# A change to a kernel

A Trainium2 kernel in raw Bass. Each change is traced through the code before it is run; then its result is given, and at the end why.

## The inputs

From the reference program:

~~~python
kernel_name = 'mk_audio_tower_d1_tok_audfeat1024_r4_b6c59b'
~~~

The reference program's inputs, by name, type and shape:

~~~text
x: float32 [8, 750, 256]
L0_attn_bind_key: float32 [256]
L0_attn_unbind_key: float32 [256]
L0_attn_gate: float32 [1]
L0_attn_decay: float32 []
L0_ffn_integration_weight: float32 [256]
L0_ffn_mu: float32 [256]
L0_ffn_router_w1: float32 [256, 64]
L0_ffn_router_b1: float32 [64]
L0_ffn_router_w2: float32 [64, 8]
L0_ffn_router_b2: float32 [8]
L0_ffn_halt_w1: float32 [256, 64]
L0_ffn_halt_b1: float32 [64]
L0_ffn_halt_w2: float32 [64, 1]
L0_ffn_halt_b2: float32 [1]
L0_ffn_expert_w1: float32 [8, 512, 64]
L0_ffn_expert_b1: float32 [8, 64]
L0_ffn_expert_w2: float32 [8, 64, 768]
L0_ffn_expert_b2: float32 [8, 768]
L0_ffn_shared_w1: float32 [512, 64]
L0_ffn_shared_b1: float32 [64]
L0_ffn_shared_w2: float32 [64, 768]
L0_ffn_shared_b2: float32 [768]
L0_ffn_shared_weight: float32 []
L0_ffn_refine_w1: float32 [256, 512]
L0_ffn_refine_b1: float32 [512]
L0_ffn_refine_w2: float32 [512, 256]
L0_ffn_refine_b2: float32 [256]
~~~

## The kernel

This version passes the check below. Parts that the changes do not touch are left out, as marked.

~~~python
import concourse.bass as bass
from concourse import mybir
from contextlib import ExitStack
P = 128
BATCH, SEQ, D = 8, 750, 256
SEG, DIL = 256, 2
NS = -(-SEQ // SEG)
NT = BATCH * NS
TAIL = (SEQ - (NS - 1) * SEG + DIL - 1) // DIL
E, HID, REF = 8, 64, 512
KD = D // P
EC = E * HID // P
PC = EC - 1
ORDER = [1, 2, 3, 4, 5, 6, 0, 7]
REP, NREP = 36, 4
MR = (NREP - 1) * REP + E
BR = 3
LN_EPS = 1e-5
_KEPT = [[("ident", P), ("part", 6), ("decay", 1), ("gate", 1), ("sw", 1), ("b1r", 1),
          ("w2r", E), ("b2r", E), ("mu", D), ("iw", D), ("rb2", D), ("w2h", 1), ("b1e", EC), ("b1s", 1),
          ("rb1", REF // P), ("hb2", 1), ("w1r", KD * HID)],
         [("w1s", 2 * KD * P), ("w1e", 2 * KD * E * HID)],
         [("r1", KD * REF)]]
_STAGED = [[("bind", KD * D), ("unbind", KD * D)],
           [("expand", PC * P), ("ends", 2 * P), ("w2a", 3 * 3 * D), ("w2b", 3 * 3 * D)],
           [("r2", REF // P * D), ("w2e", PC * 3 * D)]]
_ALL = sum(_KEPT + _STAGED, [])
def _columns(groups):
    return sum(n for group in groups for _, n in group)
def _offsets():
    at, out = 0, {}
    for name, n in _ALL:
        out[name] = (at, n)
        at += n
    return out
OFF = _offsets()
NKEPT, NSTAGED = _columns(_KEPT), _columns(_STAGED)
TAN, RB = BR * BR * D, BR * D
NWORK = NS * (TAN + RB) + 2 * BR * D + 2 * BR * D + 2 * D
class Tile:
    def __init__(self, b, s, low=None):
        self.b, self.s = b, s
        self.n = b * NS + s
        self.low = self.n if low is None else low
    def at(self, k):
        q, s = divmod(self.s + k, NS)
        return Tile(self.b + q, s, self.low + k)
    def exists(self):
        return not isinstance(self.n, int) or 0 <= self.n < NT
def passed(eng, sem, tile, back=0, per=1, step=None):
    step = per if step is None else step
    if tile.low - back < 0:
        assert isinstance(tile.n, int)
        return
    eng.wait_ge(sem, (tile.n - back) * per + step)
PARTS = [slice(0, 2), slice(2, PC)]
ENDS = [slice(0, HID), slice(HID, P)]
def audio_layer(nc, x, params, out):
    fp32, f32r, bf16 = mybir.dt.float32, mybir.dt.float32r, mybir.dt.bfloat16
    u32 = mybir.dt.uint32
    ALU, ACT, AX = mybir.AluOpType, mybir.ActivationFunctionType, mybir.AxisListType
    ctx = ExitStack()
    with ctx:
        def sb(name, shape, dt=fp32):
            return ctx.enter_context(nc.sbuf_tensor(name, shape, dt))
        def ps(name, cols):
            return ctx.enter_context(nc.psum_tensor(name, [P, cols], fp32))
        def sem(name):
            return ctx.enter_context(nc.semaphore(name))
        par = sb("par", [P, NKEPT])
        work = sb("work", [P, NWORK])
        def pv(name, rows=P):
            a, n = OFF[name]
            return par[0:rows, a:a + n]
        def staged(name, rows=P):
            a, n = OFF[name]
            return work[0:rows, a - NKEPT:a - NKEPT + n]
# ... lines 78 to 86 left out
        SK = HID + 2
# ... lines 88 to 96 left out
        small = sb("small", [P, 8])
        half, hb2h, dcol, swc, omsw, ebuf = (small[:, i:i + 1] for i in range(6))
        eps_t = sb("eps_t", [P, 1])
        mhalf_t = sb("mhalf_t", [P, 1])
        ib = sb("ib", [P, D])
        tan = [work[:, s * TAN:(s + 1) * TAN].rearrange("p (a j d) -> p a j d", a=BR, j=BR)
               for s in range(NS)]
        w0 = NS * TAN
        rb = [work[:, w0 + s * RB:w0 + (s + 1) * RB].rearrange("p (j d) -> p j d", j=BR)
              for s in range(NS)]
        w0 += NS * RB
        pq = work[:, w0:w0 + 2 * BR * D].rearrange("p (j a d) -> p j a d", j=BR, a=2)
        w0 += 2 * BR * D
        ga = pq.rearrange("p j a d -> p (j a d)")[:, 0:BR * D].rearrange("p (j d) -> p j d", j=BR)
        gw = work[:, w0:w0 + BR * D].rearrange("p (j d) -> p j d", j=BR)
        w0 += BR * D
        sp2 = work[:, w0:w0 + BR * D].rearrange("p (j d) -> p j d", j=BR)
        w0 += BR * D
        acc = work[:, w0:w0 + 2 * D].rearrange("p (a d) -> p a d", a=2)
        assert w0 + 2 * D == NWORK
        spare = work[:, NSTAGED:NSTAGED + 3 * 3 * D]
        assert NSTAGED + 3 * 3 * D <= NWORK
        xa = [sb(f"xa{s}", [P, D]) for s in range(NS)]
# ... lines 120 to 171 left out
        u1 = sb("u1", [P, D])
        t1 = sb("t1", [P, D])
        t2 = sb("t2", [P, D])
        x2 = sb("x2", [P, D])
        x2T = sb("x2T", [P, KD, P])
        rg = sb("rg", [P, REF // P, P])
        rgp = [sb(f"rg_{w}", [P, REF // P, P], f32r) for w in ("hi", "lo")]
        yt = sb("yt", [P, D])
        y = [sb(f"y{s}", [P, D]) for s in range(NS)]
        ctl = [ps("ctl0", 1024), ps("ctl1", 1024)]
        refined = ctl[0][:, 3 * D:4 * D]
        pa = ps("pa", 512)
        pb = ps("pb", 512)
        cd = ps("cd", 1024)
        pc, pd = cd[:, 0:512], cd[:, 512:1024]
        pr = ps("pr", 512) if False else None
        par_in = [sem(f"par_in{i}") for i in range(len(_KEPT))]
        stage_in = [sem(f"stage_in{i}") for i in range(len(_STAGED))]
        x_in = [sem(f"x_in{s}") for s in range(NS)]
        y_out = [sem(f"y_out{s}") for s in range(NS)]
        pad_zero, set_dve, set_act, set_pe, set_pool = (
            sem(n) for n in ("pad_zero", "set_dve", "set_act", "set_pe", "set_pool"))
        dve_link = sem("dve_link")
        (xT_ps, score_ps, eT_ps, att_ps, xnT_ps, retr_ps, xfT_ps, rh_ps, lg_ps, mT_ps, me_ps, s1_ps, e1_ps,
         halt1_ps, u1_ps, x1T_ps, s2_ps, e2_ps, halt2_ps, u2_ps, x2T_ps, rl1_ps, rl2_ps) = (
            sem(n) for n in ("xT_ps score_ps eT_ps att_ps xnT_ps retr_ps xfT_ps rh_ps lg_ps mT_ps me_ps s1_ps "
                             "e1_ps halt1_ps u1_ps x1T_ps s2_ps e2_ps halt2_ps u2_ps x2T_ps rl1_ps rl2_ps").split())
        (xT_sb, ex_sb, eT_sb, xfT_sb, rh_sb, tw_sb, mT_sb, me_sb, s1_sb, e1_sb, th1_sb, u1_sb, x1T_sb, s2_sb,
         e2_sb, th2_sb, u2_sb, x2T_sb, rg_sb, ln1_sb, ln2_sb, gh1_sb, gh2_sb,
         rgh_sb) = (
            sem(n) for n in ("xT_sb ex_sb eT_sb xfT_sb rh_sb tw_sb mT_sb me_sb s1_sb e1_sb th1_sb u1_sb x1T_sb "
                             "s2_sb e2_sb th2_sb u2_sb x2T_sb rg_sb ln1_sb ln2_sb gh1_sb gh2_sb rgh_sb").split())
        (smax_v, mv1_v, xn_v, scan_v, mv2_v, xf_v, dif_v, mask_v, hm1_v, x1_v, hm2_v, abs1_v, abs2_v,
         x2_v, y_v, gl1_v, gl2_v, pq1_v, sl1_v, sl2_v, en1_v, en2_v) = (
            sem(n) for n in ("smax_v mv1_v xn_v scan_v mv2_v xf_v dif_v mask_v hm1_v x1_v hm2_v abs1_v "
                             "abs2_v x2_v y_v gl1_v gl2_v pq1_v sl1_v sl2_v en1_v en2_v").split())
        vpe1_g, rs1_g, hx_g, vpe2_g, rs2_g, u0_g, bs_g, base_g, hl1_g, hl2_g, u1_g, rgl_g = (
            sem(n) for n in "vpe1_g rs1_g hx_g vpe2_g rs2_g u0_g bs_g base_g hl1_g hl2_g u1_g rgl_g".split())
        block = ctx.enter_context(nc.Block())
        def pairs(tile, j, c):
            return mexp[tile.s][:, 0:2 * PC, :].rearrange("p (c j) m -> p j c m", j=2)[:, j, c, :]
        def run(slot):
            for t in range(-2, NT + 3):
                slot(Tile(t // NS, t % NS))
        @block.sync
        def _(sp):
            def load(groups, i, dst, first, done):
                a = _columns(groups[0:i])
                z = a + _columns(groups[i:i + 1])
                sp.dma_start(dst[:, a:z], params[:, first + a:first + z]).then_inc(done[i], 16)
            x_pairs = x.rearrange("(r two) d -> r (two d)", two=DIL)
            load(_STAGED, 0, work, NKEPT, stage_in)
            load(_KEPT, 0, par, 0, par_in)
            for s in range(2):
                sp.dma_start(xa[s][:, :], x_pairs[s * P:(s + 1) * P, 0:D]).then_inc(x_in[s], 16)
            load(_STAGED, 1, work, NKEPT, stage_in)
            load(_STAGED, 2, work, NKEPT, stage_in)
            load(_KEPT, 1, par, 0, par_in)
            load(_KEPT, 2, par, 0, par_in)
            sp.wait_ge(pad_zero, 1)
            def slot(t):
                z, o = t.at(3), t.at(-3)
                if z.exists() and z.low > 1:
                    rows = TAIL if z.s == NS - 1 else P
                    passed(sp, att_ps, z, back=NS)
                    src = x_pairs[bass.ds(z.b * (SEQ // DIL) + z.s * P, rows), 0:D]
                    sp.dma_start(xa[z.s][0:rows, :], src).then_inc(x_in[z.s], 16)
                if o.exists():
                    passed(sp, y_v, o)
                    sp.dma_start(out[bass.ds(o.n * P, P), :], y[o.s][:, :]).then_inc(y_out[o.s], 16)
            run(slot)
            for s in range(NS):
                sp.wait_ge(y_out[s], 16 * BATCH)
        @block.gpsimd
        def _(pool):
            TT = nc.gpsimd.tensor_tensor
# ... lines 248 to 252 left out
            pool.wait_ge(set_pool, 2)
            def mask_lo(tile, j, done, gl_v, read, back):
                passed(pool, gl_v, tile)
                passed(pool, me_sb, tile, per=2, step=j + 1)
                passed(pool, read, tile, back=back, per=BR, step=j + 2)
                for c in PARTS if j == 0 else [slice(0, PC)]:
                    TT(hm[1][:, j, c, :], gl[:, c, :], pairs(tile, j, c), ALU.mult).then_inc(done, 1)
            def slot(t):
                f, n, m, o = t.at(1), t.at(-1), t.at(-2), t.at(-3)
                if t.exists():
                    for j in range(2):
                        mask_lo(t, j, hl1_g, gl1_v, *((u2_ps, 2) if m.exists() else (u1_ps, 1)))
                if o.exists():
                    passed(pool, rgh_sb, o)
                    passed(pool, rl2_ps, o, back=1)
                    TT(rgp[1][:, :, :], rg[:, :, :], rgp[0][:, :, :].bitcast(fp32), ALU.subtract).then_inc(rgl_g, 1)
                if f.exists():
                    passed(pool, mv1_v, f)
                    TT(vpe1[:, :], mv1[:, 1:2], eps_t[:, :], ALU.add).then_inc(vpe1_g, 1)
                    passed(pool, vpe1_g, f)
                    TT(rs1[:, :], vpe1[:, :], mhalf_t[:, :], ALU.pow).then_inc(rs1_g, 1)
                    passed(pool, xn_v, f)
                    passed(pool, mv2_v, f, back=1)
                    TT(hx[:, :], h[:, :], xn[:, :], ALU.add).then_inc(hx_g, 1)
                if m.exists():
                    passed(pool, x1_v, m)
                    passed(pool, x2_v, m, back=1)
                    TT(u1[:, :], x1[m.s][:, :], pv("mu"), ALU.subtract).then_inc(u1_g, 1)
                if t.exists():
                    passed(pool, y_v, t, back=NS)
                    TT(base[t.s][:, :], h2[:, :], xf[t.s][:, :], ALU.add).then_inc(bs_g, 1)
                    passed(pool, bs_g, t)
                    TT(base[t.s][:, :], base[t.s][:, :], ib[:, :], ALU.add).then_inc(base_g, 1)
                if n.exists():
                    after = (u1_ps, -1) if t.exists() else (u2_ps, 1)
                    mask_lo(n, 0, hl2_g, gl2_v, *after)
                if f.exists():
                    passed(pool, mv2_v, f)
                    TT(vpe2[:, :], mv2[:, 1:2], eps_t[:, :], ALU.add).then_inc(vpe2_g, 1)
                    passed(pool, vpe2_g, f)
                    TT(rs2[:, :], vpe2[:, :], mhalf_t[:, :], ALU.pow).then_inc(rs2_g, 1)
                if n.exists():
                    mask_lo(n, 1, hl2_g, gl2_v, *after)
                if f.exists():
                    passed(pool, xf_v, f)
                    passed(pool, x1_v, f, back=NS)
                    TT(u0[f.s][:, :], xf[f.s][:, :], pv("mu"), ALU.subtract).then_inc(u0_g, 1)
                    if f.low == 0:
                        pool.wait_ge(stage_in[2], 16)
                        pool.wait_ge(set_act, 3)
                        for name, w in (("r2", r2), ("w2e", w2e)):
                            flat = [p[:, :, :].rearrange("p c m -> p (c m)") for p in w]
                            last = TT(flat[1], staged(name), flat[0].bitcast(fp32), ALU.subtract)
                        last.then_inc(set_pool, 1)
            run(slot)
        @block.tensor
        def _(pe):
# ... lines 310 to 316 left out
            pe.wait_ge(par_in[0], 16)
            def hidden(dst, rows, w, chunks, rhs, nk, done=None):
                for c in chunks:
                    for q in range(nk):
                        last = mm(dst[0:rows, c * P:(c + 1) * P], w[:, q, c, :], rhs[:, q, :],
                                  start=(q == 0), stop=(q == nk - 1))
                if done is not None:
                    last.then_inc(done, 1)
            def shared_control(dst, sa, sb, done, ncols):
                for a in range(0, ncols, 512):
                    z = min(ncols, a + 512)
                    mm(dst[:, a:z], sa[:, :], w2sa[:, a:z], start=True, stop=False)
                    last = mm(dst[:, a:z], sb[:, :], w2sb[:, a:z], start=False, stop=True)
                last.then_inc(done, 1)
            def expert_control(dst, j, tile, hi_v, end_v, lo_g, done, ncols):
                spans = [(a, min(ncols, a + 512)) for a in range(0, ncols, 512)]
                rows = MR if j == 0 else P
# ... lines 334 to 344 left out
                for a, z in spans:
                    for c in range(PC):
                        if j == 0 and a == 0 and c == PARTS[1].start:
                            passed(pe, lo_g, tile, per=3, step=2)
                        last = mm(dst[:, a:z], hm[1][:, j, c, :], w2e[0][:, c, a:z], start=False,
                                  stop=(c == PC - 1))
                last.then_inc(done, 1)
            def slot(t):
                z, f, n, m, o = t.at(2), t.at(1), t.at(-1), t.at(-2), t.at(-3)
# ... lines 354 to 552 left out
        def _(act):
            AF = nc.scalar.activation
            act.wait_ge(par_in[0], 16)
            AF(dcol, pv("decay"), ACT.Exp, scale=-1.0)
            AF(swc, pv("sw"), ACT.Exp, scale=-1.0).then_inc(set_act, 1)
            def constants():
                AF(identb[:, :], ident, ACT.Copy)
                act.wait_ge(stage_in[1], 16)
                AF(expandb[:, :, :].rearrange("p c m -> p (c m)"), staged("expand", E), ACT.Copy)
                AF(endsb[:, :, :].rearrange("p c m -> p (c m)"), staged("ends", E), ACT.Copy)
                AF(w2b[:, :, :].rearrange("p c m -> p (c m)"), staged("w2b"), ACT.Copy)
                AF(w2a[:, :, :].rearrange("p c m -> p (c m)"), staged("w2a"), ACT.Copy).then_inc(set_act, 1)
            def state(dst, cols, tile, ps_sem, done, read):
                passed(act, ps_sem, tile)
                passed(act, read, tile, back=1)
                AF(dst[:, :, :].rearrange("p k m -> p (k m)"), pc[:, 0:cols], ACT.Copy).then_inc(done, 1)
            def shared_units(tile, s_ps, s_sb, sh, sa, sb, halt_ps, sl_v):
                passed(act, s_ps, tile)
                passed(act, halt_ps, tile, back=1)
                passed(act, sl_v, tile, back=1)
                AF(sh[:, :], pb[:, 0:P], ACT.Gelu, bias=pv("b1s"))
                AF(sa[0:HID, :], pb[0:HID, 0:P], ACT.Gelu, bias=pv("b1s", HID))
                AF(sb[0:HID, :], pb[0:HID, 0:P], ACT.Gelu, bias=pv("b1s", HID)).then_inc(s_sb, 1)
            def expert_units(tile, e_ps, e_sb):
                passed(act, e_ps, tile)
                for c in range(EC):
                    a = OFF["b1e"][0] + c
                    last = AF(ge[:, c, :], pa[:, c * P:(c + 1) * P], ACT.Gelu, bias=par[:, a:a + 1])
                    if c % (EC // 2) == EC // 2 - 1:
                        last.then_inc(e_sb, 1)
            def hi_part(tile, e_sb, gh_sb):
                passed(act, e_sb, tile, per=2)
                AF(gh[:, :, :], ge[:, :, :], ACT.Copy).then_inc(gh_sb, 1)
            def unit(tile, j, done, ps_sem, ctl_t, kinds):
                passed(act, ps_sem, tile, per=BR, step=j + 1)
                AF(tan[tile.s][:, 0:kinds, j, :], ctl_t[:, 0:kinds * D].rearrange("p (a d) -> p a d", a=kinds),
                   ACT.Tanh, scale=0.5)
                AF(rb[tile.s][:, j, :], ctl_t[:, 0:D], ACT.Relu).then_inc(done, 1)
            def slot(t):
                z, f, n, m, o = t.at(2), t.at(1), t.at(-1), t.at(-2), t.at(-3)
                if t.exists():
                    passed(act, en2_v, t, back=NS, per=2)
                    passed(act, hl2_g, t, back=NS, per=3)
                    for i, (lo, hi) in enumerate(((0, 4), (4, 2 * PC + 1))):
                        passed(act, me_ps, t, per=2, step=i + 1)
                        AF(mexp[t.s][:, lo:hi, :].rearrange("p c m -> p (c m)"), cd[:, lo * P:hi * P],
                           ACT.Copy).then_inc(me_sb, 1)
                        if i == 0:
                            hi_part(t, e1_sb, gh1_sb)
                    passed(act, dif_v, t)
                    AF(tw[:, :], dif[:, :], ACT.Tanh, scale=0.5).then_inc(tw_sb, 1)
                    if t.low == 0:
                        act.wait_ge(set_dve, 2)
                        act.wait_ge(set_pool, 3)
                    passed(act, x2_v, t, back=NS)
                    unit(t, 0, u1_sb, u1_ps, ctl[0], 2)
                if f.exists():
                    passed(act, eT_ps, f)
                    passed(act, att_ps, f, back=1)
                    AF(eT[:, :], pc[:, 0:P], ACT.Copy).then_inc(eT_sb, 1)
                    if f.low == 0:
                        constants()
                if t.exists():
                    passed(act, halt1_ps, t)
                    AF(th1[:, t.s:t.s + 1], pb[:, 0:1], ACT.Tanh, scale=0.5, bias=hb2h).then_inc(th1_sb, 1)
                if o.exists():
                    passed(act, rl1_ps, o)
                    passed(act, rgl_g, o, back=1)
                    for c in range(REF // P):
                        a = OFF["rb1"][0] + c
                        last = AF(rg[:, c, :], ctl[1][:, 512 + c * P:512 + (c + 1) * P], ACT.Gelu,
                                  bias=par[:, a:a + 1])
                    last.then_inc(rg_sb, 1)
                    passed(act, rg_sb, o)
                    passed(act, rl2_ps, o, back=1)
                    AF(rgp[0][:, :, :], rg[:, :, :], ACT.Copy).then_inc(rgh_sb, 1)
                if t.exists():
                    unit(t, 1, u1_sb, u1_ps, ctl[1], 2)
                if t.exists():
                    unit(t, 2, u1_sb, u1_ps, ctl[0], 2)
                if n.exists():
                    state(x1T, 2 * D, n, x1T_ps, x1T_sb, e2_ps)
                if z.exists():
                    passed(act, xT_ps, z)
                    AF(xT[:, :, :].rearrange("p k m -> p (k m)"), pc[:, 0:D], ACT.Copy).then_inc(xT_sb, 1)
                if n.exists():
                    shared_units(n, s2_ps, s2_sb, sh2, sa2, sb2, halt2_ps, sl2_v)
                    if t.exists():
                        passed(act, hm1_v, t, per=3)
                        passed(act, gl1_v, t)
                    else:
                        passed(act, hm2_v, n, back=1, per=3)
                        passed(act, gl2_v, n, back=1)
                    expert_units(n, e2_ps, e2_sb)
                    hi_part(n, e2_sb, gh2_sb)
                    passed(act, pq1_v, n)
                    unit(n, 0, u2_sb, u2_ps, ctl[1], 3)
                nc.scalar.preload_act_table_set("natural_log_exp_and_others")
                if m.exists():
                    passed(act, abs2_v, m)
                    AF(tan[m.s][:, 0, :, :], tan[m.s][:, 0, :, :], ACT.Ln, scale=0.5, bias=half).then_inc(ln2_sb, 1)
                if t.exists():
                    passed(act, abs1_v, t)
                    AF(tan[t.s][:, 0, :, :], tan[t.s][:, 0, :, :], ACT.Ln, scale=0.5, bias=half).then_inc(ln1_sb, 1)
                if z.exists():
                    passed(act, smax_v, z)
                    passed(act, eT_ps, z, back=1)
                    AF(ex[:, :], sc[:, :], ACT.Exp, bias=nmx[:, z.s:z.s + 1],
                       accum_out=esum[:, z.s:z.s + 1]).then_inc(ex_sb, 1)
                nc.scalar.preload_act_table_set("gelu_and_others")
                if f.exists() and f.low == 0:
                    act.wait_ge(stage_in[2], 16)
                    AF(r2[0][:, :, :].rearrange("p c m -> p (c m)"), staged("r2"), ACT.Copy)
                    AF(w2e[0][:, :, :].rearrange("p c m -> p (c m)"), staged("w2e"), ACT.Copy).then_inc(set_act, 1)
                if n.exists():
                    passed(act, halt2_ps, n)
                    AF(th2[:, n.s:n.s + 1], pb[:, 0:1], ACT.Tanh, scale=0.5, bias=hb2h).then_inc(th2_sb, 1)
                    unit(n, 1, u2_sb, u2_ps, ctl[0], 3)
                if f.exists():
                    state(xfT, D, f, xfT_ps, xfT_sb, e1_ps)
                if f.exists():
                    passed(act, rh_ps, f)
                    AF(rh[:, :], pd[0:HID, 0:P], ACT.Gelu, bias=pv("b1r", HID)).then_inc(rh_sb, 1)
                if m.exists():
                    state(x2T, D, m, x2T_ps, x2T_sb, rl1_ps)
                if n.exists():
                    unit(n, 2, u2_sb, u2_ps, ctl[1], 3)
                if f.exists():
                    shared_units(f, s1_ps, s1_sb, sh1, sa1, sb1, halt1_ps, sl1_v)
                if f.exists():
                    passed(act, mT_ps, f)
                    passed(act, u2_ps, f, back=NS, per=BR)
                    AF(end[f.s][0:MR, :, 1, :], pc[0:MR, 0:2 * P].rearrange("p (j m) -> p j m", j=2), ACT.Copy)
                    AF(maskT[:, :, :].rearrange("p j m -> p (j m)"), pc[0:E, 0:2 * P], ACT.Copy).then_inc(mT_sb, 1)
                    if n.exists():
                        passed(act, hm2_v, n, per=3)
# ... lines 689 to 695 left out
        def _(dve):
            V = nc.vector
            links = [0]
            def link(ins):
                links[0] += 1
                ins.then_inc(dve_link, 1)
                dve.wait_ge(dve_link, links[0])
# ... lines 703 to 713 left out
            link(V.tensor_scalar(decays[:, :], decays[:, :], dcol, None, ALU.mult))
            link(V.tensor_scalar(swc, swc, 1.0, None, ALU.add))
            link(V.reciprocal(swc, swc))
            link(V.tensor_scalar(omsw, swc, -1.0, 1.0, ALU.mult, ALU.add))
            for s in range(NS):
                link(V.tensor_copy(w3[s][:, 0:1], swc))
            link(V.tensor_scalar(hb2h, pv("hb2"), 0.5, None, ALU.mult))
            for s in (sb1, sb2):
                V.tensor_copy(s[HID:SK, :], ones[HID:SK, :])
            dve.wait_ge(set_pe, 1)
            V.tensor_scalar(mix[:, :, :].rearrange("p k m -> p (k m)"), pa[:, :], pv("gate"), None,
                            ALU.mult).then_inc(set_dve, 1)
            part = [par[:, OFF["part"][0] + i:OFF["part"][0] + i + 1] for i in range(6)]
            def split_shared():
                dve.wait_ge(set_act, 2)
                low = spare.rearrange("p (k m) -> p k m", k=3)
                link(V.tensor_tensor(spare, staged("w2b"), w2b[:, :, :].rearrange("p k m -> p (k m)").bitcast(fp32),
                                     ALU.subtract))
                for k in range(3):
                    last = V.tensor_scalar(low[:, k, :], low[:, k, :], part[3 + k], None, ALU.mult)
                link(last)
                for k in range(3):
                    last = V.scalar_tensor_tensor(w2b[:, k, :], w2b[:, k, :].bitcast(fp32), part[k], low[:, k, :],
                                                  ALU.mult, ALU.add)
                last.then_inc(set_dve, 1)
            def shared_lo(tile, s_sb, sh, sa, done):
                passed(dve, s_sb, tile)
                V.tensor_tensor(sa[HID:P, :], sh[0:HID, :], sa[0:HID, :].bitcast(fp32), ALU.subtract).then_inc(done, 1)
            def magnitude(tile, u_sb, done):
                passed(dve, u_sb, tile, per=BR)
                bits = tan[tile.s][:, 0, :, :].bitcast(u32)
                V.tensor_scalar(bits, bits, 0x7FFFFFFF, None, ALU.bitwise_and).then_inc(done, 1)
            def mask_hi(tile, j, e_sb, done, read, back):
                passed(dve, read, tile, back=back, per=BR, step=j + 2)
                for i, c in enumerate(PARTS if j == 0 else [slice(0, PC)]):
                    passed(dve, me_sb, tile, per=2, step=i + j + 1)
                    passed(dve, e_sb, tile, per=2, step=i + j + 1)
                    ins = V.tensor_tensor(hm[0][:, j, c, :], ge[:, c, :], pairs(tile, j, c), ALU.mult)
                    if i + j == 0:
                        ins.then_inc(done, 1)
                r = ENDS[j]
                twice = [HID, 2, P]
                V.tensor_tensor(end[tile.s][r, j, :, :], ge[r, PC:EC, :].to_broadcast(twice),
                                mexp[tile.s][r, 2 * PC:2 * PC + 1, :].to_broadcast(twice), ALU.mult).then_inc(done, 1)
            def end_lo(tile, gl_v, done):
                passed(dve, gl_v, tile)
                for j in range(2):
                    r = ENDS[j]
                    V.tensor_tensor(end[tile.s][ENDS[1 - j], j, 0, :], gl[r, PC, :], mexp[tile.s][r, 2 * PC, :],
                                    ALU.mult).then_inc(done, 1)
            def part_lo(tile, gh_sb, gl_v, read, back):
                passed(dve, gh_sb, tile)
                passed(dve, read, tile, back=back, per=3)
                V.tensor_tensor(gl[:, :, :], ge[:, :, :], gh[:, :, :].bitcast(fp32), ALU.subtract).then_inc(gl_v, 1)
            def output(o):
                passed(dve, rl2_ps, o)
                link(V.tensor_tensor(yt[:, :], refined, pv("iw"), ALU.mult))
                passed(dve, base_g, o)
                if o.b > 0:
                    dve.wait_ge(y_out[o.s], 16 * o.b)
                V.tensor_tensor(y[o.s][:, :], yt[:, :], base[o.s][:, :], ALU.add).then_inc(y_v, 1)
            def slot(t):
                z, f, n, m, o = t.at(2), t.at(1), t.at(-1), t.at(-2), t.at(-3)
                if m.exists() and not n.exists():
                    magnitude(m, u2_sb, abs2_v)
                if t.exists():
                    last_ps, last_g, back = (u2_ps, hl2_g, 2) if m.exists() else (u1_ps, hl1_g, 1)
                    mask_hi(t, 0, e1_sb, hm1_v, last_ps, back)
                    part_lo(t, gh1_sb, gl1_v, last_g, back)
                    mask_hi(t, 1, e1_sb, hm1_v, last_ps, back)
                    end_lo(t, gl1_v, en1_v)
                if n.exists():
                    passed(dve, pq1_v, n)
                    link(V.tensor_scalar(acc[:, :, :], pq[:, 0, :, :], w3[n.s][:, 0:1], None, ALU.mult))
                    for j in range(1, BR):
                        link(V.scalar_tensor_tensor(acc[:, :, :], pq[:, j, :, :], w3[n.s][:, j:j + 1], acc[:, :, :],
                                                    ALU.mult, ALU.add))
                    passed(dve, th1_sb, n)
                    link(V.tensor_scalar(nh[:, :], th1[:, n.s:n.s + 1], -0.5, -0.5, ALU.mult, ALU.add))
                    passed(dve, u0_g, n)
                    link(V.tensor_scalar(t1[:, :], u0[n.s][:, :], nh[:, :], None, ALU.mult))
                    V.tensor_tensor(v1[n.s][:, :], acc[:, 0, :], t1[:, :], ALU.mult)
                    link(V.tensor_tensor(t2[:, :], acc[:, 1, :], t1[:, :], ALU.mult))
                    V.scalar_tensor_tensor(x1[n.s][:, :], t2[:, :], 0.05, xf[n.s][:, :], ALU.mult,
                                           ALU.add).then_inc(x1_v, 1)
                if t.exists():
                    passed(dve, tw_sb, t)
                    V.tensor_scalar(w3[t.s][:, 1:2], tw[:, :], 0.5, 0.5, ALU.mult, ALU.add)
                    link(V.tensor_scalar(w3[t.s][:, 2:3], tw[:, :], -0.5, 0.5, ALU.mult, ALU.add))
                    link(V.tensor_scalar(w3[t.s][:, 1:3], w3[t.s][:, 1:3], omsw, None, ALU.mult))
                if f.exists():
                    passed(dve, ex_sb, f)
                    link(V.reciprocal(rinv[:, :], esum[:, f.s:f.s + 1]))
                    passed(dve, att_ps, f)
                    passed(dve, hx_g, f, back=1)
                    link(V.tensor_scalar(h[:, :], pd[:, 0:D], rinv[:, :], None, ALU.mult))
                    link(V.bn_stats(st[:, :], h[:, :]))
                    passed(dve, rs1_g, f, back=1)
                    V.bn_aggr(mv1[:, :], st[:, :]).then_inc(mv1_v, 1)
                if m.exists() and n.exists():
                    magnitude(m, u2_sb, abs2_v)
                if f.exists():
                    passed(dve, rs1_g, f)
                    passed(dve, mv1_v, f)
                    passed(dve, xnT_ps, f, back=1)
                    V.tensor_scalar(xn[:, :], h[:, :], mv1[:, 0:1], rs1[:, :], ALU.subtract,
                                    ALU.mult).then_inc(xn_v, 1)
                if m.exists():
                    for j in range(BR):
                        last = V.tensor_scalar(gw[:, j, :], tan[m.s][:, 1, j, :], 1.0, w3[m.s][:, j:j + 1],
                                               ALU.add, ALU.mult)
                    link(last)
                if t.exists():
                    magnitude(t, u1_sb, abs1_v)
                if o.exists() and n.exists():
                    output(o)
                if z.exists():
                    passed(dve, score_ps, z)
                    passed(dve, ex_sb, z, back=1)
                    link(V.tensor_scalar(sc[:, :], pd[:, 0:P], float(D) ** -0.5, None, ALU.mult, ALU.max,
                                         accum_out=smx[:, z.s:z.s + 1]))
                    V.tensor_scalar(nmx[:, z.s:z.s + 1], smx[:, z.s:z.s + 1], -1.0, None,
                                    ALU.mult).then_inc(smax_v, 1)
                if n.exists():
                    shared_lo(n, s2_sb, sh2, sa2, sl2_v)
                if f.exists():
                    passed(dve, xnT_ps, f)
                    for q in range(KD):
                        carry = 0.0 if f.s == 0 else holo[f.s - 1][:, q, P - 1:P]
                        if f.s and q == 0:
                            passed(dve, scan_v, f, back=1)
                        last = V.tensor_tensor_scan(holo[f.s][:, q, :], decays[:, :], pc[:, q * P:(q + 1) * P], carry,
                                                    ALU.mult, ALU.add)
                    last.then_inc(scan_v, 1)
                if m.exists():
                    link(V.scalar_tensor_tensor(ga[:, :, :], tan[m.s][:, 2, :, :], 1.0, gw[:, :, :], ALU.add, ALU.mult))
                    link(V.tensor_tensor(t1[:, :], ga[:, 0, :], ga[:, 1, :], ALU.add))
                if n.exists():
                    if t.exists():
                        mask_hi(n, 0, e2_sb, hm2_v, u1_ps, -1)
                        part_lo(n, gh2_sb, gl2_v, hl1_g, -1)
                        mask_hi(n, 1, e2_sb, hm2_v, u1_ps, -1)
                    else:
                        mask_hi(n, 0, e2_sb, hm2_v, u2_ps, 1)
                        part_lo(n, gh2_sb, gl2_v, hl2_g, 1)
                        mask_hi(n, 1, e2_sb, hm2_v, u2_ps, 1)
                    end_lo(n, gl2_v, en2_v)
                if f.exists():
                    passed(dve, retr_ps, f)
                    passed(dve, hx_g, f)
                    passed(dve, base_g, f, back=1)
                    link(V.tensor_tensor(h2[:, :], pd[:, 0:D], hx[:, :], ALU.add))
                    link(V.bn_stats(st[:, :], h2[:, :]))
                    V.bn_aggr(mv2[:, :], st[:, :]).then_inc(mv2_v, 1)
                if m.exists():
                    link(V.tensor_tensor(t1[:, :], t1[:, :], ga[:, 2, :], ALU.add))
                    link(V.scalar_tensor_tensor(t1[:, :], t1[:, :], 0.5, v1[m.s][:, :], ALU.mult, ALU.mult))
                if f.exists():
                    passed(dve, rs2_g, f)
                    passed(dve, mv2_v, f)
                    V.tensor_scalar(xf[f.s][:, :], h2[:, :], mv2[:, 0:1], rs2[:, :], ALU.subtract,
                                    ALU.mult).then_inc(xf_v, 1)
                    if f.low == 0:
                        split_shared()
                if m.exists():
                    passed(dve, ln2_sb, m)
                    link(V.tensor_tensor(sp2[:, :, :], rb[m.s][:, :, :], tan[m.s][:, 0, :, :], ALU.subtract))
                    link(V.tensor_tensor(sp2[:, :, :], sp2[:, :, :], gw[:, :, :], ALU.mult))
                    passed(dve, th2_sb, m)
                    V.tensor_scalar(h2c[:, :], th2[:, m.s:m.s + 1], 0.025, 0.025, ALU.mult, ALU.add)
                    link(V.tensor_tensor(t2[:, :], sp2[:, 0, :], sp2[:, 1, :], ALU.add))
                    link(V.tensor_tensor(t2[:, :], t2[:, :], sp2[:, 2, :], ALU.add))
                    passed(dve, u1_g, m)
                    link(V.tensor_tensor(t2[:, :], t2[:, :], u1[:, :], ALU.mult))
                    link(V.tensor_tensor(t1[:, :], t1[:, :], t2[:, :], ALU.subtract))
                    passed(dve, x2T_ps, m, back=1)
                    V.scalar_tensor_tensor(x2[:, :], t1[:, :], h2c[:, :], x1[m.s][:, :], ALU.mult,
                                           ALU.add).then_inc(x2_v, 1)
                if o.exists() and not n.exists():
                    output(o)
                if f.exists():
# ... lines 895 to 897 left out
                    second = top[:, 1:2]
                    V.tensor_scalar(over[:, :], lg[:, :], second, None, ALU.is_gt)
                    V.tensor_scalar(tied[:, :], lg[:, :], second, None, ALU.is_equal)
                    link(V.tensor_scalar(need[:, :], top[:, 0:1], second, 1.0, ALU.is_equal, ALU.add))
                    link(V.tensor_tensor_scan(count[:, :], ones[:, 0:E], tied[:, :], 0.0, ALU.mult, ALU.add))
# ... lines 903 to 907 left out
                    for j in range(2):
                        last = V.scalar_tensor_tensor(
                            mask[:, j, :].rearrange("p (r m) -> p r m", r=NREP)[:, :, 0:E],
                            place[:, :].unsqueeze(1).to_broadcast(copies), float(j + 1),
                            chosen[:, :].unsqueeze(1).to_broadcast(copies), ALU.is_equal, ALU.mult)
                    last.then_inc(mask_v, 1)
                    link(V.scalar_tensor_tensor(side[:, :], place[:, :], 1.5, chosen[:, :], ALU.subtract, ALU.mult))
                    passed(dve, tw_sb, f, back=1)
                    V.scalar_tensor_tensor(side[:, :], lg[:, :], -2.0, side[:, :], ALU.mult, ALU.mult,
                                           accum_out=dif[:, :]).then_inc(dif_v, 1)
                    shared_lo(f, s1_sb, sh1, sa1, sl1_v)
                if t.exists():
                    passed(dve, ln1_sb, t)
                    sp = pq[:, :, 0, :]
                    link(V.tensor_tensor(sp, rb[t.s][:, :, :], tan[t.s][:, 0, :, :], ALU.subtract))
                    V.scalar_tensor_tensor(pq[:, :, 1, :], tan[t.s][:, 1, :, :], 1.0, sp, ALU.add,
                                           ALU.mult).then_inc(pq1_v, 1)
            run(slot)
def _pack(i):
    import numpy as np
    a = {n: np.zeros((P, w), np.float32) for n, w in _ALL}
    a["ident"][:] = np.eye(P)
    for k, e in enumerate(ORDER[0:2 * PC]):
        a["expand"][e, k * HID:(k + 1) * HID] = 1
    for j in range(2):
        a["ends"][ORDER[2 * PC + j], j * P + j * HID:j * P + (j + 1) * HID] = 1
    raised = np.zeros((P, 3), np.float32)
    raised[HID, 0] = 1
    raised[2 * REP:2 * REP + E, 1] = 1
    raised[0:E, 2] = 1
    a["part"][:] = np.concatenate([raised, 1 - raised], axis=1)
    turn = (-(np.arange(D)[:, None] + np.arange(D)[None, :])) % D
    for name, key in (("bind", "L0_attn_bind_key"), ("unbind", "L0_attn_unbind_key")):
        a[name][:] = i[key][turn].reshape(KD, P, D).transpose(1, 0, 2).reshape(P, KD * D)
    a["decay"][:] = i["L0_attn_decay"]
    a["gate"][:] = i["L0_attn_gate"]
    f = {k[len("L0_ffn_"):]: v for k, v in i.items() if k.startswith("L0_ffn_")}
    a["sw"][:] = f["shared_weight"]
    chunks = lambda w: w.reshape(-1, P, w.shape[1]).transpose(1, 0, 2)
    a["w1r"][:] = chunks(f["router_w1"]).reshape(P, -1)
    a["b1r"][0:HID, 0] = f["router_b1"]
    a["w2r"][0:HID] = f["router_w2"]
    a["b2r"][:] = f["router_b2"]
    a["mu"][:] = f["mu"]
    a["iw"][:] = f["integration_weight"]
    a["rb2"][:] = f["refine_b2"]
    w1 = f["expert_w1"][ORDER].transpose(1, 0, 2).reshape(2 * D, E * HID)
    a["w1e"][:] = chunks(w1).reshape(P, -1)
    s = a["w1s"].reshape(P, 2 * KD, P)
    s[:, :, 0:HID] = chunks(f["shared_w1"])
    s[:, 0:KD, HID:P] = chunks(f["halt_w1"])
    order = np.r_[D:3 * D, 0:D]
    w2, b2 = f["expert_w2"][:, :, order], f["expert_b2"][:, order]
    a["w2e"][:] = chunks(w2[ORDER[0:2 * PC]].reshape(2 * PC * HID, 3 * D)).reshape(P, -1)
    twice = lambda w: np.tile(w, (P // HID, 1))
    a["w2a"][:] = np.concatenate([twice(w) for w in (f["shared_w2"][:, order], w2[ORDER[-2]], w2[ORDER[-1]])], axis=1)
    w2b = a["w2b"].reshape(P, 3, 3 * D)
    w2b[0:HID, 0] = f["shared_w2"][:, order]
    w2b[HID:HID + 2, 0] = f["shared_b2"][order]
    w2b[0:HID, 1] = w2[ORDER[-2]]
    w2b[HID:P, 2] = w2[ORDER[-1]]
    for r in range(2):
        w2b[(2 + r) * REP:(2 + r) * REP + E, 1] = b2
        w2b[r * REP:r * REP + E, 2] = b2
    a["w2h"][HID:P] = f["halt_w2"]
    a["r1"][:] = chunks(f["refine_w1"]).reshape(P, -1)
    a["r2"][:] = chunks(f["refine_w2"]).reshape(P, -1)
    a["b1e"][:] = f["expert_b1"][ORDER].reshape(EC, P).T
    a["b1s"][:, 0] = np.r_[f["shared_b1"], f["halt_b1"]]
    a["rb1"][:] = f["refine_b1"].reshape(REF // P, P).T
    a["hb2"][:] = f["halt_b2"]
    return np.concatenate([a[n] for n, _ in _ALL], axis=1)
def kernel(**inputs):
# ... lines 981 to 987 left out
    args = [nc.dram_tensor(n, a.shape, _mybir.dt.from_np(a.dtype), kind="ExternalInput").ap()
            for n, a in arrays.items()]
    out = nc.dram_tensor("out_dram", (NT * P, D), _mybir.dt.float32, kind="ExternalOutput").ap()
# ... lines 991 to 994 left out
~~~

## The check

Each version is built for the chip and then run in the instruction-level simulator with its race detector on. The run must end, and the outputs must be finite and agree with the reference within bounds. A version can fail by a data race, a semaphore race, a deadlock, NaN or inf, wrong values, a read of memory that it has not written, or a refusal by the build. The simulator fills memory that was never written with NaN and refuses most reads of bytes that still belong to an earlier tile. The race detector takes semaphore waits and drains, with what follows from them, as order. Queue order serves between TensorE's matmuls and transposes, except in the row-tile case below; on another engine it does not order a compute instruction's write after an earlier compute instruction's read, whatever the distance. It also counts as data races, when nothing orders them, two engines on one PSUM bank and 32-partition quadrant, reads included; two matmuls from different row tiles of one tiling mode into one bank and quadrant; and two Pool instructions in which different Q7 cores both read or both write the same 16 partitions, the cores being counted from each operand's start partition. A wait on an engine's compute instruction covers its earlier compute instructions. Most reads of SBUF or PSUM bytes last written under another tensor's name are refused, padding included.

## Change 1, to the kernel above

~~~diff
--- before.py
+++ after.py
@@ -107,7 +107,6 @@
         w0 += NS * RB
         pq = work[:, w0:w0 + 2 * BR * D].rearrange("p (j a d) -> p j a d", j=BR, a=2)
         w0 += 2 * BR * D
-        ga = pq.rearrange("p j a d -> p (j a d)")[:, 0:BR * D].rearrange("p (j d) -> p j d", j=BR)
         gw = work[:, w0:w0 + BR * D].rearrange("p (j d) -> p j d", j=BR)
         w0 += BR * D
         sp2 = work[:, w0:w0 + BR * D].rearrange("p (j d) -> p j d", j=BR)
@@ -184,7 +183,6 @@
         pb = ps("pb", 512)
         cd = ps("cd", 1024)
         pc, pd = cd[:, 0:512], cd[:, 512:1024]
-        pr = ps("pr", 512) if False else None
         par_in = [sem(f"par_in{i}") for i in range(len(_KEPT))]
         stage_in = [sem(f"stage_in{i}") for i in range(len(_STAGED))]
         x_in = [sem(f"x_in{s}") for s in range(NS)]
@@ -197,14 +195,14 @@
             sem(n) for n in ("xT_ps score_ps eT_ps att_ps xnT_ps retr_ps xfT_ps rh_ps lg_ps mT_ps me_ps s1_ps "
                              "e1_ps halt1_ps u1_ps x1T_ps s2_ps e2_ps halt2_ps u2_ps x2T_ps rl1_ps rl2_ps").split())
         (xT_sb, ex_sb, eT_sb, xfT_sb, rh_sb, tw_sb, mT_sb, me_sb, s1_sb, e1_sb, th1_sb, u1_sb, x1T_sb, s2_sb,
-         e2_sb, th2_sb, u2_sb, x2T_sb, rg_sb, ln1_sb, ln2_sb, gh1_sb, gh2_sb,
+         e2_sb, th2_sb, u2_sb, x2T_sb, rg_sb, sp1_sb, sp2_sb, gh1_sb, gh2_sb,
          rgh_sb) = (
             sem(n) for n in ("xT_sb ex_sb eT_sb xfT_sb rh_sb tw_sb mT_sb me_sb s1_sb e1_sb th1_sb u1_sb x1T_sb "
-                             "s2_sb e2_sb th2_sb u2_sb x2T_sb rg_sb ln1_sb ln2_sb gh1_sb gh2_sb rgh_sb").split())
-        (smax_v, mv1_v, xn_v, scan_v, mv2_v, xf_v, dif_v, mask_v, hm1_v, x1_v, hm2_v, abs1_v, abs2_v,
+                             "s2_sb e2_sb th2_sb u2_sb x2T_sb rg_sb sp1_sb sp2_sb gh1_sb gh2_sb rgh_sb").split())
+        (smax_v, mv1_v, xn_v, scan_v, mv2_v, xf_v, dif_v, mask_v, hm1_v, x1_v, hm2_v,
          x2_v, y_v, gl1_v, gl2_v, pq1_v, sl1_v, sl2_v, en1_v, en2_v) = (
-            sem(n) for n in ("smax_v mv1_v xn_v scan_v mv2_v xf_v dif_v mask_v hm1_v x1_v hm2_v abs1_v "
-                             "abs2_v x2_v y_v gl1_v gl2_v pq1_v sl1_v sl2_v en1_v en2_v").split())
+            sem(n) for n in ("smax_v mv1_v xn_v scan_v mv2_v xf_v dif_v mask_v hm1_v x1_v hm2_v "
+                             "x2_v y_v gl1_v gl2_v pq1_v sl1_v sl2_v en1_v en2_v").split())
         vpe1_g, rs1_g, hx_g, vpe2_g, rs2_g, u0_g, bs_g, base_g, hl1_g, hl2_g, u1_g, rgl_g = (
             sem(n) for n in "vpe1_g rs1_g hx_g vpe2_g rs2_g u0_g bs_g base_g hl1_g hl2_g u1_g rgl_g".split())
         block = ctx.enter_context(nc.Block())
@@ -585,9 +583,9 @@
                 AF(gh[:, :, :], ge[:, :, :], ACT.Copy).then_inc(gh_sb, 1)
             def unit(tile, j, done, ps_sem, ctl_t, kinds):
                 passed(act, ps_sem, tile, per=BR, step=j + 1)
-                AF(tan[tile.s][:, 0:kinds, j, :], ctl_t[:, 0:kinds * D].rearrange("p (a d) -> p a d", a=kinds),
-                   ACT.Tanh, scale=0.5)
-                AF(rb[tile.s][:, j, :], ctl_t[:, 0:D], ACT.Relu).then_inc(done, 1)
+                AF(tan[tile.s][:, 1:kinds, j, :],
+                   ctl_t[:, D:kinds * D].rearrange("p (a d) -> p a d", a=kinds - 1), ACT.Tanh, scale=0.5)
+                AF(rb[tile.s][:, j, :], ctl_t[:, 0:D], ACT.Copy).then_inc(done, 1)
             def slot(t):
                 z, f, n, m, o = t.at(2), t.at(1), t.at(-1), t.at(-2), t.at(-3)
                 if t.exists():
@@ -647,13 +645,15 @@
                     hi_part(n, e2_sb, gh2_sb)
                     passed(act, pq1_v, n)
                     unit(n, 0, u2_sb, u2_ps, ctl[1], 3)
-                nc.scalar.preload_act_table_set("natural_log_exp_and_others")
+                nc.scalar.preload_act_table_set("softplus")
                 if m.exists():
-                    passed(act, abs2_v, m)
-                    AF(tan[m.s][:, 0, :, :], tan[m.s][:, 0, :, :], ACT.Ln, scale=0.5, bias=half).then_inc(ln2_sb, 1)
-                if t.exists():
-                    passed(act, abs1_v, t)
-                    AF(tan[t.s][:, 0, :, :], tan[t.s][:, 0, :, :], ACT.Ln, scale=0.5, bias=half).then_inc(ln1_sb, 1)
+                    passed(act, u2_sb, m, per=BR)
+                    AF(rb[m.s][:, :, :], rb[m.s][:, :, :], ACT.Softplus).then_inc(sp2_sb, 1)
+                if t.exists():
+                    passed(act, u1_sb, t, per=BR)
+                    passed(act, x1_v, t, back=1)
+                    AF(pq[:, :, 0, :], rb[t.s][:, :, :], ACT.Softplus).then_inc(sp1_sb, 1)
+                nc.scalar.preload_act_table_set("exp_and_others")
                 if z.exists():
                     passed(act, smax_v, z)
                     passed(act, eT_ps, z, back=1)
@@ -739,10 +739,6 @@
             def shared_lo(tile, s_sb, sh, sa, done):
                 passed(dve, s_sb, tile)
                 V.tensor_tensor(sa[HID:P, :], sh[0:HID, :], sa[0:HID, :].bitcast(fp32), ALU.subtract).then_inc(done, 1)
-            def magnitude(tile, u_sb, done):
-                passed(dve, u_sb, tile, per=BR)
-                bits = tan[tile.s][:, 0, :, :].bitcast(u32)
-                V.tensor_scalar(bits, bits, 0x7FFFFFFF, None, ALU.bitwise_and).then_inc(done, 1)
             def mask_hi(tile, j, e_sb, done, read, back):
                 passed(dve, read, tile, back=back, per=BR, step=j + 2)
                 for i, c in enumerate(PARTS if j == 0 else [slice(0, PC)]):
@@ -774,8 +770,6 @@
                 V.tensor_tensor(y[o.s][:, :], yt[:, :], base[o.s][:, :], ALU.add).then_inc(y_v, 1)
             def slot(t):
                 z, f, n, m, o = t.at(2), t.at(1), t.at(-1), t.at(-2), t.at(-3)
-                if m.exists() and not n.exists():
-                    magnitude(m, u2_sb, abs2_v)
                 if t.exists():
                     last_ps, last_g, back = (u2_ps, hl2_g, 2) if m.exists() else (u1_ps, hl1_g, 1)
                     mask_hi(t, 0, e1_sb, hm1_v, last_ps, back)
@@ -810,8 +804,6 @@
                     link(V.bn_stats(st[:, :], h[:, :]))
                     passed(dve, rs1_g, f, back=1)
                     V.bn_aggr(mv1[:, :], st[:, :]).then_inc(mv1_v, 1)
-                if m.exists() and n.exists():
-                    magnitude(m, u2_sb, abs2_v)
                 if f.exists():
                     passed(dve, rs1_g, f)
                     passed(dve, mv1_v, f)
@@ -819,12 +811,11 @@
                     V.tensor_scalar(xn[:, :], h[:, :], mv1[:, 0:1], rs1[:, :], ALU.subtract,
                                     ALU.mult).then_inc(xn_v, 1)
                 if m.exists():
+                    passed(dve, u2_sb, m, per=BR)
                     for j in range(BR):
                         last = V.tensor_scalar(gw[:, j, :], tan[m.s][:, 1, j, :], 1.0, w3[m.s][:, j:j + 1],
                                                ALU.add, ALU.mult)
                     link(last)
-                if t.exists():
-                    magnitude(t, u1_sb, abs1_v)
                 if o.exists() and n.exists():
                     output(o)
                 if z.exists():
@@ -846,8 +837,8 @@
                                                     ALU.mult, ALU.add)
                     last.then_inc(scan_v, 1)
                 if m.exists():
-                    link(V.scalar_tensor_tensor(ga[:, :, :], tan[m.s][:, 2, :, :], 1.0, gw[:, :, :], ALU.add, ALU.mult))
-                    link(V.tensor_tensor(t1[:, :], ga[:, 0, :], ga[:, 1, :], ALU.add))
+                    link(V.scalar_tensor_tensor(tan[m.s][:, 0, :, :], tan[m.s][:, 2, :, :], 1.0, gw[:, :, :], ALU.add, ALU.mult))
+                    link(V.tensor_tensor(t1[:, :], tan[m.s][:, 0, 0, :], tan[m.s][:, 0, 1, :], ALU.add))
                 if n.exists():
                     if t.exists():
                         mask_hi(n, 0, e2_sb, hm2_v, u1_ps, -1)
@@ -866,7 +857,7 @@
                     link(V.bn_stats(st[:, :], h2[:, :]))
                     V.bn_aggr(mv2[:, :], st[:, :]).then_inc(mv2_v, 1)
                 if m.exists():
-                    link(V.tensor_tensor(t1[:, :], t1[:, :], ga[:, 2, :], ALU.add))
+                    link(V.tensor_tensor(t1[:, :], t1[:, :], tan[m.s][:, 0, 2, :], ALU.add))
                     link(V.scalar_tensor_tensor(t1[:, :], t1[:, :], 0.5, v1[m.s][:, :], ALU.mult, ALU.mult))
                 if f.exists():
                     passed(dve, rs2_g, f)
@@ -876,9 +867,8 @@
                     if f.low == 0:
                         split_shared()
                 if m.exists():
-                    passed(dve, ln2_sb, m)
-                    link(V.tensor_tensor(sp2[:, :, :], rb[m.s][:, :, :], tan[m.s][:, 0, :, :], ALU.subtract))
-                    link(V.tensor_tensor(sp2[:, :, :], sp2[:, :, :], gw[:, :, :], ALU.mult))
+                    passed(dve, sp2_sb, m)
+                    link(V.tensor_tensor(sp2[:, :, :], rb[m.s][:, :, :], gw[:, :, :], ALU.mult))
                     passed(dve, th2_sb, m)
                     V.tensor_scalar(h2c[:, :], th2[:, m.s:m.s + 1], 0.025, 0.025, ALU.mult, ALU.add)
                     link(V.tensor_tensor(t2[:, :], sp2[:, 0, :], sp2[:, 1, :], ALU.add))
@@ -917,10 +907,8 @@
                                            accum_out=dif[:, :]).then_inc(dif_v, 1)
                     shared_lo(f, s1_sb, sh1, sa1, sl1_v)
                 if t.exists():
-                    passed(dve, ln1_sb, t)
-                    sp = pq[:, :, 0, :]
-                    link(V.tensor_tensor(sp, rb[t.s][:, :, :], tan[t.s][:, 0, :, :], ALU.subtract))
-                    V.scalar_tensor_tensor(pq[:, :, 1, :], tan[t.s][:, 1, :, :], 1.0, sp, ALU.add,
+                    passed(dve, sp1_sb, t)
+                    V.scalar_tensor_tensor(pq[:, :, 1, :], tan[t.s][:, 1, :, :], 1.0, pq[:, :, 0, :], ALU.add,
                                            ALU.mult).then_inc(pq1_v, 1)
             run(slot)
 def _pack(i):
~~~

### Trace

1. Hunks in order.
 - The `ga` view of `pq` is deleted.
 - The dead `pr` line is deleted.
 - `ln1_sb`/`ln2_sb` become `sp1_sb`/`sp2_sb`; `abs1_v`/`abs2_v` vanish.
 - `unit` applies Tanh only to kinds 1 and up, and copies the first D columns into `rb` where it applied Relu.
 - Two in-place Ln instructions become Softplus: `rb`→`rb` for m, `rb`→`pq[:, :, 0, :]` for t. The table preloads change.
 - `magnitude` and its three calls go; DVE gains a `u2_sb` wait before `gw`.
 - `ga` is replaced by `tan[m.s][:, 0]`.
 - The `sp2` subtraction goes; the final `pq` product waits `sp1_sb`.

2. Arithmetic. The old form was relu(u) − ln(0.5 + 0.5·|tanh(u/2)|). Since 0.5 + 0.5·tanh(|u|/2) = 1/(1+e^−|u|), this is max(u,0) + ln(1+e^−|u|), which is softplus(u). The new form takes `rb` = u by Copy and applies Softplus. `pq[:, :, 1]` stays (tan1+1)·softplus, and `sp2` stays softplus·gw. The values agree mathematically.

3. Shapes of `unit`. With kinds=2 the input is columns 256:512, rearranged with a=1 to [128,1,256], and the output is `tan[:, 1:2, j, :]`. With kinds=3 the input is columns 256:768, two kinds, and the output `1:3`. Both match. The kinds=3 read spans two banks, a subset of the former 0:768, so no new bank is touched. The `rb` copy reads 0:256 as before.

4. Does ACT's Softplus see all of `rb`? For t, `passed(act, u1_sb, t, per=BR)` waits for 3·t.n+3, which units j=0,1,2 of t have incremented earlier in the same ACT slot. At t=0 that is 3. For m, `u2_sb` ≥ 3·m.n+3, and unit(m,2) ran in the previous slot, when m was n. Both waits can be met from ACT's own earlier instructions, and only ACT increments these semaphores.

5. Overwrite of `rb` after the t Softplus. `unit(n, 0, u2_sb, ...)` next slot is behind `passed(act, pq1_v, n)`; DVE signals that after `passed(dve, sp1_sb, t)`. So the Softplus read of `rb` is complete before the copy writes it. Three tiles later, unit(t,0,u1) is behind `passed(act, x2_v, t, back=NS)`, and x2 follows the linked `sp2` read, which follows `sp2_sb`. That closes both the write-after-read and the write-after-write.

6. New ACT write of `pq[:, :, 0, :]`. Earlier users on DVE are the pq1 product of n and the acc chain of n. The acc operations are linked, and `x1_v` comes after them. ACT waits `passed(act, x1_v, t, back=1)`: for t=5 it is ≥5, meaning x1 of tiles 0..4. For t=0, low−back is −1, so there is no wait, and no tile has used `pq`. With `ga` gone, nothing else in DVE writes `pq`; in the old code `ga` of m would have collided with this ACT write, and moving it away removes that.

7. First use of `pq` over staged bytes. `pq` lies in `work`, where `spare` and staged loads may also lie. At t.low==0 ACT waits `set_dve` 2 and `set_pool` 3 before unit(t,0), earlier in the same slot than Softplus. `set_dve` 2 follows split_shared, the user of `spare`. Pool's third increment follows its staged `r2`/`w2e` subtraction. The tensor name is `work` in all cases.

8. DVE writing `tan[m.s][:, 0]`. Since `unit` no longer writes kind 0, the only writer is this DVE instruction, and its readers are DVE. The write is inside `link`, and the sums reading entries 0, 1 and 2 are linked too, so the next write to that slot three tiles on follows. All three j entries are written before they are read. Staged bytes underneath: DVE has waited `u2_sb` m, and ACT's tile-0 waits on setup precede that. Could any old read of kind 0 survive? Both `sp` subtractions and both Ln are gone.

9. Reads by DVE of `tan` and `rb`. `gw` reads `tan[m][:,1]`: the added `passed(dve, u2_sb, m, per=BR)` covers it, and `tan[m][:,2]` follows on the same wait. The `pq` product reads `tan[t][:,1]`; `sp1_sb` is incremented by an ACT instruction later than all the units of t, so it covers them. `sp2` reads `rb[m]` behind `sp2_sb`, and `gw` was linked.

10. What did the removed waits and link carry? `magnitude` carried `u1_sb`/`u2_sb`; step 9 replaces them. The removed link before the `pq` product also fenced `side`, `dif` and shared_lo. The next writers of those are in a later slot, after that slot's many links, such as the `acc` chain, `h` and `bn_stats`. The product writes `pq[:, :, 1]`, whose last readers were linked. The removed link before `sp2` guarded only its own intermediate value. DVE's printed reads of `pd` and `refined` keep their explicit waits `score_ps`, `att_ps`, `retr_ps` and `rl2_ps`. TensorE's waits are left out and cannot be read.

11. Deadlock. At slot t ACT waits `x1_v` of n. DVE reaches x1 after mask_hi, part_lo and end_lo of t, plus `pq1_v` and `th1_sb` of n from the previous slot and `u0_g`. The old ACT wait on `abs1_v` t stood later in the DVE slot than x1, so the new wait is met sooner. DVE's `u2_sb` m comes from the previous ACT slot. `sp1_sb` and `sp2_sb` stand where DVE waited `ln1_sb` and `ln2_sb`. In slot NT, t is absent and n=23: ACT's m Softplus for tile 22 needs only `u2_sb`; no cycle.

12. Tables. Softplus is preceded by `preload_act_table_set("softplus")`, Exp by `"exp_and_others"`, then the retained `"gelu_and_others"` serves Gelu and Tanh as before. The Trainium skill lists `exp_and_others` and `gelu_and_others`, but neither Softplus nor a set of that name, and warns that a function missing from the active set gives garbage without a fault, though a compiler pass normally inserts loads. Whether the builder knows the name and whether the simulator evaluates Softplus is not decided by any printed line. No size changes; semaphores fall by two.

13. Weighing. No printed line yields a race, a cycle, an unwritten read or a wrong value. The riskiest new access is ACT's write of `pq[:, :, 0, :]` while DVE may still read the previous tile; `passed(act, x1_v, t, back=1)` closes it. The remaining doubt is the Softplus function and its set name at build time. The forecast is a pass, with a build refusal next.

Verdict before the run: it passes the check (chance of passing: 69 in 100).

### Result

The version passed the check. It also gave the right result on a Trainium2 chip.

## Why change 1 passed

A near version failed with a data race:

~~~text
RaceCondition: Single-core race (core 0)
READ(work) without proper synchronization with prior op WRITE(work) which is Activation instruction #1146, but this READ is only synchronized with Activation instructions through #1144.
Prior Instruction I-8600 : ACT Activation wait:S[u2_ps]>=68 out=[dt.float32@work_set+3328:[[12800, 128], [768, 2], [1, 256]]] in=[dt.float32@ctl0_set+256:[[1024, 128], [1, 512]], 0, 0.5, 0] func=ActivationFunctionType.Tanh 
[cut]
~~~

From that version to this one:

~~~diff
--- before.py
+++ after.py
@@ -184,5 +184,4 @@
         cd = ps("cd", 1024)
         pc, pd = cd[:, 0:512], cd[:, 512:1024]
-        pr = ps("pr", 512) if False else None
         par_in = [sem(f"par_in{i}") for i in range(len(_KEPT))]
         stage_in = [sem(f"stage_in{i}") for i in range(len(_STAGED))]
@@ -813,4 +812,5 @@
                                     ALU.mult).then_inc(xn_v, 1)
                 if m.exists():
+                    passed(dve, u2_sb, m, per=BR)
                     for j in range(BR):
                         last = V.tensor_scalar(gw[:, j, :], tan[m.s][:, 1, j, :], 1.0, w3[m.s][:, j:j + 1],
~~~

The most fragile point is the removal of `magnitude`. In the kernel before, its `passed(dve, u_sb, tile, per=BR)` also ordered DVE's later reads of `tan[m.s]` after ACT's Tanh. The version that passes keeps that order with `passed(dve, u2_sb, m, per=BR)` in front of the `gw` loop.

The near version lacks this line. Its message names an ACT Tanh with `S[u2_ps]>=68`. Since 68 = 22·3 + 2, this is unit j=1 of tile 22 (s=1). The output offset agrees: 2304 + 768 + 256 = 3328. The unordered READ is likely DVE's `gw` at j=1, which reads `tan[m.s][:, 1, j, :]` in slot 24. The message does not name the reader.

In that slot t and f do not exist, so DVE has no later wait on ACT in front of `gw`: `th1_sb` of tile 23 was signalled before that Tanh. In a middle slot, `mask_hi(t, ...)` waits on `me_sb`, which ACT increments after the previous slot's units, and so hides the omission.

The deciding rule comes from the check: semaphore waits give order, and a wait on an engine's compute instruction covers its earlier compute instructions. The added wait requires 3·22 + 3 = 69, which unit j=2 supplies.

The trace in hindsight. The forecast was right. Step 9 decided it: "the added `passed(dve, u2_sb, m, per=BR)` covers it". Step 10 rightly named that wait as `magnitude`'s replacement. Neither step showed that the drain slots are where no other wait helps, and step 13 instead ranked the `pq[:, :, 0, :]` write as riskiest. Step 12 left open whether the builder knows the Softplus set and whether the simulator evaluates Softplus; the pass settles both, and the reported chip result was right. Step 10 left TensorE's omitted waits unread; the simulator pass shows no race through them there.

To carry over. When a removed instruction carried a semaphore wait, look for later reads on the same engine that relied on it, and test them in the last slots, where the guards `t.exists()` and `f.exists()` drop the other waits that would cover them.
